# Two layers of cross-attention and top-two expert feed-forward with final normalisation

A Trainium2 kernel in raw Bass, and a series of changes to it. Each change is traced through the code, then its result is given.

The kernel writes one instruction stream per engine and orders the streams with counting semaphores alone. In each of two layers, `steps` walks `B + 2` steps over 16 batches. At any step the engines work on different batches: row statistics on Vector, normalisation and exponentials on Scalar, products on the Tensor engine into eight PSUM banks, and reciprocal square roots and scatters on Pool. A `Stage` gives each kind of work a semaphore with a fixed number of increments per batch, pair of batches or tile, and its `wait` turns a batch or tile number into a count; `hear` and `tell` mark single events. Pairs of batches are routed: `choose` takes the top two experts, `read_ranks` and `place` compute row numbers, and Pool scatters the rows to DRAM, where the expert loop works on tiles. Layer 1 first adds the weighted expert rows of layer 0, loaded into the four slots of `ob`, to `x`.

## The inputs

The reference program's inputs, by name, type and shape:

~~~text
x: float32 [16, 128, 128]
ctx_512: float32 [16, 77, 64]
g_xattn: float32 [2]
g_ffn: float32 [2]
L0_xattn_Wq: float32 [128, 128]
L0_xattn_Wkv: float32 [256, 64]
L0_xattn_Wo: float32 [128, 128]
L0_ffn_gate_w: float32 [128, 8]
L0_ffn_w1: float32 [8, 128, 512]
L0_ffn_w2: float32 [8, 512, 128]
L1_xattn_Wq: float32 [128, 128]
L1_xattn_bq: float32 [128]
L1_xattn_Wk: float32 [64, 128]
L1_xattn_bk: float32 [128]
L1_xattn_Wv: float32 [64, 128]
L1_xattn_bv: float32 [128]
L1_xattn_Wo: float32 [128, 128]
L1_xattn_bo: float32 [128]
L1_ffn_Wr: float32 [8, 128]
L1_ffn_br: float32 [8]
L1_ffn_W1: float32 [8, 512, 128]
L1_ffn_b1: float32 [8, 512]
L1_ffn_W2: float32 [8, 128, 512]
L1_ffn_b2: float32 [8, 128]
L1_ffn_gamma: float32 [128]
L1_ffn_beta: float32 [128]
~~~

## The kernel

This version passes the check below. Parts that the changes do not touch are left out, as marked.

~~~python
from contextlib import ExitStack
import concourse.bass as bass
from concourse import mybir
F32 = mybir.dt.float32
I32 = mybir.dt.int32
U32 = mybir.dt.uint32
BF16 = mybir.dt.bfloat16
ALU = mybir.AluOpType
ACT = mybir.ActivationFunctionType
AX = mybir.AxisListType
P = 128
B = 16
D = 128
T = 128
KL = 77
C = 64
H = 16
HD = D // H
E = 8
F = 512
FC = F // P
EPS = 1e-5
SCALE = HD ** -0.5
NTOK = B * T
NPAIR = 2 * NTOK
REGION = P + NTOK
ROW = D + 1 + 8
NT = 39
UN = 4
G = 4
NC = 3
KC = 27
KS = 25
SL = 32
M = G * SL
W = NC * G * KC
VE = 4
ROOM = 4000
L_GROUPS = ((0, 2), (2, 6), (6, 10), (10, 14), (14, 16))
L_LOADS = ((0, 2), (2, 4), (4, 8), (8, 12), (12, 16))
L_ADDS = (2, 5, 7, 10, 13, 14, 15)
class Step:
    def __init__(self, c, i=None):
        self.c, self.i = c, i
    def back(self, n):
        return Step(self.c - n, self.i)
# ... lines 47 to 52 left out
    def slot(self, n):
        return self.c % n
class Stage:
    def __init__(self, sem, n, every=1, base=0):
        self.sem, self.n, self.every, self.base = sem, n, every, base
    def wait(self, eng, b, k=None):
        v = b.lap(self.every, self.n, self.base + (self.n if k is None else k))
        if not isinstance(v, int) or v > self.base:
            eng.wait_ge(self.sem, v)
# ... lines 62 to 65 left out
    def __getitem__(self, r):
        return self.sems[r]
    def wait(self, eng, b):
        r = b.slot(UN)
        v = b.lap(UN, self.per, self.per + self.done[r])
        if not isinstance(v, int) or v > self.done[r]:
            eng.wait_ge(self.sems[r], v)
# ... lines 73 to 75 left out
def build(nc, a, out):
    ctx = ExitStack()
    with ctx:
        def sb(name, shape, dt=F32):
            return ctx.enter_context(nc.sbuf_tensor(name, shape, dt))
        def sem(name):
            return ctx.enter_context(nc.semaphore(name))
# ... lines 83 to 114 left out
        fmv = sb("fmv", [P, 2, 2])
        frs = sb("frs", [P, 2, 4])
        xfT = sb("xfT", [P, 2 * T])
        lg = sb("lg", [P, 2, E])
# ... lines 119 to 125 left out
        w01 = sb("w01", [P, B * 2])
        w01g = sb("w01g", [P, B * 2])
        rk = sb("rk", [P, 2, E])
        pick = sb("pick", [P, 4, E])
# ... lines 130 to 162 left out
        lrs = sb("lrs", [P, 4, B])
        ident = sb("ident", [P, P])
        identb = sb("identb", [P, P], BF16)
        tri = sb("tri", [P, P], BF16)
        onesb = sb("onesb", [P, P], BF16)
        less = sb("less", [P, G, SL], BF16)
        keep = sb("keep", [M, NC, G * HD])
        keep_v = sb("keep_v", [M, NC, G, G * HD])
        of_head = sb("of_head", [P, 7 * G])
        rows = sb("rows", [P, G, G])
        mask = sb("mask", [P, G])
        wide = sb("wide", [P, 512], BF16)
        mhalf = sb("mhalf", [P, 4])
        iota8 = sb("iota8", [P, E])
        regoff = sb("regoff", [P, E])
        iota16 = sb("iota16", [P, B])
        iotat = sb("iotat", [P, NT])
        iotap = sb("iotap", [P, 1])
        tok = sb("tok", [P, B])
        altbase = sb("altbase", [P, NT])
        region7 = sb("region7", [P, E])
        first_row = sb("first_row", [P, NT])
        preload = sb("preload", [P, 2])
        lt8 = sb("lt8", [P, E, E])
        zero_row = sb("zero_row", [P, ROW])
        g_in = sb("g_in", [P, 4])
        tg = sb("tg", [P, 4])
        gate = [sb(f"gate{l}", [P, E]) for l in range(2)]
        wq = [sb(f"wq{l}", [P, D]) for l in range(2)]
        wk = [sb(f"wk{l}", [C + 1, D]) for l in range(2)]
        wv = [sb(f"wv{l}", [C + 1, D]) for l in range(2)]
        wo = [sb(f"wo{l}", [P, D]) for l in range(2)]
        w_nat = sb("w_nat", [P, 2, D])
        wr_nat = sb("wr_nat", [E, D])
        wkv_nat = sb("wkv_nat", [P, 2, C])
        br = sb("br", [P, E])
        bo_in = sb("bo_in", [65, D])
        bo_res = sb("bo_res", [65, D])
        bo_hi = sb("bo_hi", [65, 2, D], BF16)
        bo_3 = sb("bo_3", [65, D], BF16)
        bq = sb("bq", [P, 1])
        bqs = sb("bqs", [P, 1])
        gam = sb("gam", [P, D])
        bet = sb("bet", [P, D])
        b1_in = sb("b1_in", [32, P])
        b1_cols = sb("b1_cols", [P, FC * E])
        b2_rows = kz[:, :, :, :].rearrange("p b c m -> p (b c m)")[:, 0:E * F]
        r_col = sb("r_col", [P, NT], I32)
        banks = ctx.enter_context(nc.psum_tensor("banks", [P, 8 * 512], F32))
        bank = [banks[:, 512 * i:512 * (i + 1)] for i in range(8)]
        xg_dram = nc.dram_tensor("xg_rows", [E * REGION, ROW], F32, kind="Internal").ap()
        o_dram = [nc.dram_tensor(f"o_rows{l}", [NPAIR + NT * P, D], F32, kind="Internal").ap() for l in range(2)]
        ld = {k: sem("ld_" + k) for k in
              ("x0", "x1", "x2", "x3", "ctx", "w0", "g0", "w1", "wa1", "wa2", "wb1", "wb2", "bias")}
        const = sem("const")
        own = {e: sem("own_" + e) for e in ("pool", "dve", "act", "pe")}
        told = {k: sem("m_" + k) for k in
                ("wide", "ident", "rows", "keep", "less", "consts", "tg", "wT", "w", "mask", "ones", "woT", "woS", "late", "w01g", "gate1", "gate1S", "cols",
                 "k0_0a", "k0_0d") + tuple(f"{k}{g}" for k in ("ctxT", "ctxS") for g in range(3)) + tuple(
                    f"{k}{l}_{g}" for l in range(2) for k, n in (("k", 3), ("kzd", 3), ("kza", 3))
                    for g in range(n)) + tuple(f"{k}{l}" for l in range(2) for k in ("count", "rowsT", "tiles", "gap", "gexp"))}
        def tell(eng, name):
            eng.sem_inc(told[name], 1)
        def hear(eng, name):
            eng.wait_ge(told[name], 1)
        def say(ins, name):
            ins.then_inc(told[name], 1)
        counts = {e: 0 for e in own}
        def linker(eng, name):
            def link(ins):
                counts[name] += 1
                ins.then_inc(own[name], 1)
                eng.wait_ge(own[name], counts[name])
            return link
        ONE = dict(cmb=2, ln1=2, xn=1, t1=1, c1=1, q=1, qe=1, sc=4, mx=2, mp=2, mt=1, mtc=1, st=4, ex=4,
                   pv=2, rc=2, wo=1, x2=1,
                   xt=1, xtc=1, id=3, wc=1, m1=1, act=FC, m2=1, oc=1)
        PAIR = dict(rs1=4, f1=4, rs2=4, f2=2, t2=1, c2=1, lg=1, f3=7, rk=1, f4=3, cu=2)
        both = {k: sem(f"s_{k}") for k in ONE | PAIR}
        per_tile = ("xt", "xtc", "id", "wc", "m1", "act", "m2", "oc")
        layers = [
            {k: Stage(both[k], n, 1, l * n * (NT if k in per_tile else 0 if k == "cmb" else B)) for k, n in ONE.items()}
            | {k: Stage(both[k], n, 2, l * n * (B // 2 - (k == "cu"))) for k, n in PAIR.items()}
            for l in range(2)]
        s_scaled, s_first = sem("s_scaled"), sem("s_first")
        l_row = [sem(f"l_row{g}") for g in range(len(L_LOADS))]
        l_sum, l_mv, l_rs = sem("l_sum"), sem("l_mv"), sem("l_rs")
# ... lines 250 to 260 left out
        SC_LAYER = 64 * B // 4
        block = ctx.enter_context(nc.Block())
        def apart(eng):
            eng.nop(nofuse=True)
        def seq(b):
            return slice(b.c * D, (b.c + 1) * D)
        def live(b):
            return 0 <= b.c < B
        def steps(step, more=lambda s: None):
            for s in range(B + 2):
                step(Step(s))
                more(s)
        def windows(ap, n):
            return bass.AP(ap.tensor, ap.offset, [ap.ap[0], [KL, n], [KS, NC], [1, KC]])
# ... lines 275 to 277 left out
        def k_rows(g):
            return slice(6 * g * KL, min(6 * g + 6, B) * KL)
        def by_group(ap, o):
            return ap[:, :].rearrange("p (g r) -> p g r", g=G)[:, :, o:o + G]
        def live_pair(b):
            return b.c % 2 == 1 and live(b)
        def chosen(s):
            if s.c >= B:
                return THIRD if s.c == B else None
            return s.back(6) if live_pair(s.back(6)) else None
        def placed(s):
            if s.c > B:
                return THIRD
            return s.back(7) if live_pair(s.back(7)) else None
        LAST, PRIOR, THIRD, FOURTH = Step(B - 1), Step(B - 3), Step(B - 5), Step(B - 7)
        LOGITS, COUNT = 2 * T, 2 * T + 2 * E
        def row(v):
            return v.rearrange("(o d) -> o d", o=1)
        LATE = [
# ... lines 297 to 308 left out
        def late_batch(s):
            return s + 1 if VE <= s + 1 < B and s >= 3 else None
        def tile_live(t):
            return t.i is not None or 0 <= t.c < NT
        @block.sync
        def _(sp):
            def load(dst, src, key):
                sp.dma_start(dst, src).then_inc(ld[key], 16)
# ... lines 317 to 337 left out
            def attention():
                S = layers[1]
                for c in range(B):
                    s = Step(c)
                    S["cmb"].wait(sp, s.back(UN))
                    for k in range(2):
                        sp.dma_start(ob[s.slot(UN)][:, k, :], o_dram[0][k * NTOK + c * T:k * NTOK + (c + 1) * T, :])\
                            .then_inc(s_ob[s.slot(UN)], 16)
            def load_tiles(l):
                S = layers[l]
# ... lines 348 to 375 left out
            def pair_rows(k, lo, hi):
                return o_dram[1][k * NTOK + lo * T:k * NTOK + hi * T, :].rearrange("(b p) d -> p b d", p=P)
# ... lines 378 to 389 left out
        def _(pool):
            link = linker(pool, "pool")
            def fill(out_, pattern, base, mult, keep=ALU.not_equal, value=1.0):
                link(pool.affine_select(out=out_, in_=out_, compare_op=keep, fill=value, base=base,
                                        pattern=pattern, channel_multiplier=mult))
# ... lines 395 to 409 left out
            for lo, hi, first in ((0, 1, 0), (1, NC, KC - KS)):
                part_ = keep[:, lo:hi, :].rearrange("p c (j d) -> p c j d", j=G)
                fill(part_, [[0, hi - lo], [-SL, G], [0, HD]], -first, 1, ALU.is_ge, 0.0)
                fill(part_, [[0, hi - lo], [SL, G], [0, HD]], KC - 1, -1, ALU.is_ge, 0.0)
            link(pool.tensor_copy(keep_v[:, :, :, :], keep[:, :, :].unsqueeze(2).to_broadcast([M, NC, G, G * HD])))
            link(pool.memset(kz[:, :, :, :].rearrange("p b c (j k) -> p (b c j) k", j=G)[:, :, KC:SL], 0.0))
            tell(pool, "keep")
            link(pool.memset(mhalf[:, :], -0.5))
            link(pool.tensor_copy(identb[:, :], ident[:, :]))
            pair = ident[:, :].rearrange("p (g a j) -> p g a j", g=G, a=8)
            four = of_head[:, 0:4 * G].rearrange("p (g j) -> p g j", g=G)
            two = of_head[:, 4 * G:6 * G].rearrange("p (g j) -> p g j", g=2)
# ... lines 422 to 424 left out
            link(pool.tensor_tensor(one, two[:, 0, :], two[:, 1, :], ALU.add))
            link(pool.memset(less[:, :, :], 0.0))
            link(pool.tensor_scalar(less[:, :, 0:KC], one.unsqueeze(2).to_broadcast([P, G, KC]), -1.0, None, ALU.mult))
            for r in range(2):
                link(pool.memset(mxp[r][:, :], 0.0))
            tell(pool, "less")
            def constants():
                link(pool.memset(bo_3[:, :], 0.0))
# ... lines 433 to 448 left out
                link(pool.tensor_copy(xfa[:, :, D], tok[:, :]))
                tell(pool, "consts")
            def rsqrt(stage_, b, out_, tmp, var, exp_):
                apart(pool)
# ... lines 453 to 455 left out
            def attention(l):
                S = layers[l]
# ... lines 458 to 470 left out
                def placed_rows(b):
                    S["f4"].wait(pool, b)
                    S["f2"].wait(pool, b)
                def deviations(b):
                    S["f1"].wait(pool, b)
                    rsqrt(S["rs2"], b, frs[:, :, 1], frs[:, :, 0], fmv[:, :, 1], mhalf[:, 0:2])
                    S["rs2"].wait(pool, b, 2)
                    pool.tensor_tensor(frs[:, :, 2], fmv[:, :, 0], frs[:, :, 1], ALU.mult).then_inc(S["rs2"].sem, 1)
                    S["rs2"].wait(pool, b, 3)
                    pool.tensor_scalar(frs[:, :, 3], frs[:, :, 2], -1.0, None, ALU.mult).then_inc(S["rs2"].sem, 1)
                def step(s):
                    b4, b8, b9 = (s.back(n) for n in (4, 8, 9))
                    if live_pair(b4):
                        deviations(b4)
                    if s.c == B:
                        placed_rows(FOURTH.back(2))
                        scatter(FOURTH.back(2), 1)
                    if s.c == B + 1:
                        scatter(FOURTH, 1)
                    if l == 1 and UN <= s.c + 3 < B:
                        n = Step(s.c + 3)
                        pool.wait_ge(s_scaled, n.c - UN + 1)
                        pool.tensor_tensor(x[:, seq(n)], ob[n.slot(UN)][:, 0, :], x[:, seq(n)], ALU.add)\
                            .then_inc(s_first, 1)
                    if live(s) and s.c % 2 == 0:
                        rs, of = S["rs1"], Step(s.c + 1)
                        eps_, r_, q_, nq = (rstd[:, k, :] for k in range(4))
                        two = mv[:, s.slot(UN):s.slot(UN) + 2, :]
                        S["ln1"].wait(pool, of)
                        S["xn"].wait(pool, s.back(1))
                        rsqrt(rs, of, r_, eps_, two[:, :, 1], mhalf[:, 0:2])
                        rs.wait(pool, of, 2)
                        pool.tensor_tensor(q_, two[:, :, 0], r_, ALU.mult).then_inc(rs.sem, 1)
                        rs.wait(pool, of, 3)
                        pool.tensor_scalar(nq, q_, -1.0, None, ALU.mult).then_inc(rs.sem, 1)
                    if placed(s):
                        counted(placed(s))
                    for b, js in ((b8, (0,)), (b9, (1,))):
                        if live_pair(b) and s.c < B:
                            placed_rows(b)
                            for j in js:
                                scatter(b, j)
# ... lines 513 to 518 left out
                def tail():
                    scatter(THIRD, 1)
                    deviations(LAST)
                    counted(PRIOR)
                    for b in (PRIOR, LAST):
                        placed_rows(b)
                        scatter(b, 0)
                        scatter(b, 1)
                return step, tail
            def scatter_tiles(l):
                S = layers[l]
# ... lines 530 to 540 left out
            def more(s):
                if s == 0:
                    constants()
# ... lines 544 to 566 left out
        def _(pe):
            link = linker(pe, "pe")
            def mm(out_, lhsT, rhs, start=True, stop=True):
                return pe.matmul(out_, lhsT, rhs, start=start, stop=stop)
            def tr(out_, in_, n, idn=ident):
                return pe.transpose(out_, in_, idn[0:n, 0:n])
            def unread(o, n):
                for _ in range(n):
                    mm(o, wide[:, 0:P], wide[:, 0:o.shape[1]])
            def keys(l, g, o, half=""):
                r = k_rows(g)
# ... lines 578 to 585 left out
            def kept(l, g):
                return ("kza0_0", "kzd0_0") if (l, g) == (0, 0) else ("kzd0_2",) if (l, g) == (0, 2) else (f"kza{l}_{g}",)
# ... lines 588 to 612 left out
            def more(l):
                def first(s):
                    if s == 0:
                        unread(bank[2][:, :], 4)
                    if s == 1:
                        for b in range(VE):
                            vals(0, b, bank[2][:, b * NC * G * HD:])
                def warm_up(s):
                    if s == 0:
                        unread(bank[2][:, :], 2)
                return first if l == 0 else warm_up
# ... lines 624 to 630 left out
            def attention(l):
                S = layers[l]
# ... lines 633 to 639 left out
                def upper_scores(b):
                    S["qe"].wait(pe, b)
                    if l == 0 and b.c == 0:
                        hear(pe, "woS")
                        pe.wait_ge(v_kept, VE)
                    if l == 1 and b.c == 0:
                        hear(pe, "gate1S")
# ... lines 647 to 686 left out
                def more_values(s):
                    if late_batch(s.c) is not None:
# ... lines 689 to 693 left out
                        if placed(s):
                            S["f4"].wait(pe, placed(s), 1)
                        vals(0, late_batch(s.c), bank[7][:, 288:])
                def weights(b):
# ... lines 698 to 716 left out
                def turn_rows(b, o):
                    S["f2"].wait(pe, b)
                    for j in range(2):
                        ins = tr(o[:, j * P:(j + 1) * P], xfa[:, b.c - 1 + j, 0:D], P)
# ... lines 721 to 735 left out
                def step(s):
# ... lines 737 to 762 left out
                    if live_pair(b5) and s.c < B:
                        if placed(s):
                            S["f4"].wait(pe, placed(s), 1)
                        if l == 0:
                            pe.wait_ge(v_kept, min(s.c + 1, B))
# ... lines 768 to 770 left out
                    if live_pair(b4):
# ... lines 772 to 775 left out
                        if placed(s):
                            S["f4"].wait(pe, placed(s), 1)
                        turn_rows(b4, bank[7])
                    if live(b1) and b1.c > 0:
                        upper_scores(b1)
                def tail():
                    weighted(LAST)
                    weights(LAST)
                    values(LAST, bank[5])
                    logits(PRIOR, bank[7])
                    project(LAST)
                    if l == 0:
                        pe.wait_ge(ld["w1"], 16 * len(LATE))
                        tr(bank[1][:, 0:E], wr_nat[:, :], E)
                        say(tr(bank[1][:, E:E + FC * E], b1_in[:, :], FC * E), "gate1")
                        for g, o in enumerate((3, 4, 0)):
                            keys(1, g, bank[o])
                    else:
                        pe.wait_ge(ld["wb1"], 16)
                        pe.wait_ge(ld["wb2"], 16)
                        for g in range(4):
                            turn(g)
                    ranks(PRIOR, Step(B - 1))
                    turn_rows(LAST, bank[6])
                    logits(LAST, bank[6])
                    if l == 0:
                        for b in range(8, 12):
                            vals(1, b, bank[5][:, (b - 8) * NC * G * HD:])
                    else:
                        for g in range(4, 6):
                            turn(g)
                    ranks(LAST, Step(B - 1))
                    for n, counted in enumerate((cum[:, :], mb[:, 0, :], mb[:, 1, :])):
                        ins = mm(bank[6][:, COUNT:COUNT + E], onesb[:, :], counted, n == 0, n == 2)
                    say(ins, f"count{l}")
                    if l == 0:
                        S["f4"].wait(pe, LAST, 1)
                        for b in range(12, B):
                            vals(1, b, bank[7][:, (b - 12) * NC * G * HD:])
                        pe.wait_ge(ld["wa1"], 16)
                        pe.wait_ge(ld["wa2"], 16)
                    else:
                        for g in range(6, 2 * E):
                            turn(g)
                return step, tail
            def experts(l):
                S = layers[l]
# ... lines 823 to 856 left out
            for l in range(2):
                S = layers[l]
# ... lines 859 to 875 left out
        def _(act):
# ... lines 877 to 879 left out
            def masked(l, g, js, src, half=""):
                hear(act, f"k{l}_{g}{half}")
                r = k_rows(g)
                for j in js:
                    dst, n = k_of(r, j)
                    link(act.activation(dst, windows(src[:, :], n), ACT.Identity,
                                        scale=mask[:, j:j + 1], bias=zero_row[:, 0:1]))
                tell(act, f"kza{l}_{g}")
            def set_up():
# ... lines 889 to 892 left out
                act.wait_ge(ld["g0"], 16 * 3)
                say(act.activation(tg[:, :], g_in[:, :], ACT.Tanh), "tg")
                hear(act, "rows")
                hear(act, "mask")
                masked(0, 0, (0, 1), bank[5], "a")
            def more(l):
                def first(s):
                    if s == 0:
                        hear(act, "woT")
                        say(copy(wo[0][:, :], bank[3][:, 0:P]), "woS")
                    if s == 1:
                        masked(0, 1, range(G), bank[6])
                return first if l == 0 else lambda s: None
# ... lines 906 to 909 left out
            def attention(l):
                S = layers[l]
                def exps(b, g, n):
                    S["st"].wait(act, b, n)
                    act.activation(probs[b.slot(2)][g][:, :], bank[(4, 5, 0, 1)[g]][0:M, 0:NC * T], ACT.Exp)\
                        .then_inc(S["ex"].sem, 1)
                def normed(s):
                    S["rs1"].wait(act, Step(s.c | 1))
                    S["t1"].wait(act, s.back(2))
                    r = s.slot(2)
                    act.activation(xn[r][:, :], x[:, seq(s)], ACT.Identity, scale=rstd[:, 1, r:r + 1],
                                   bias=rstd[:, 3, r:r + 1]).then_inc(S["xn"].sem, 1)
                def copied(b, o):
                    S["lg"].wait(act, b.back(2))
                    copy(xfT[:, :], o[:, 0:2 * P]).then_inc(S["c2"].sem, 1)
                def step(s):
                    b1, b2, b3, b4 = (s.back(n) for n in (1, 2, 3, 4))
                    if l == 1 and UN <= s.c + 3 < B:
                        n = Step(s.c + 3)
                        s_ob.wait(act, n)
                        rows0 = ob[n.slot(UN)][:, 0, :]
                        act.activation(rows0, rows0, ACT.Identity, scale=w01g[:, 2 * n.c:2 * n.c + 1],
                                       bias=zero_row[:, 0:1]).then_inc(s_scaled, 1)
                    if live(s) and s.c == 1:
                        normed(s)
                    if live(b1):
                        S["q"].wait(act, b1)
                        S["st"].wait(act, b3)
                        if l == 0:
                            ins = act.activation(q_s[b1.slot(2)][:, :], bank[5][:, NC * T:NC * T + P], ACT.Copy, scale=SCALE)
                        else:
                            ins = act.activation(q_s[b1.slot(2)][:, :], bank[5][:, NC * T:NC * T + P], ACT.Identity,
                                                 scale=SCALE, bias=bqs[:, :])
                        ins.then_inc(S["qe"].sem, 1)
                    if live(s) and s.c != 1:
                        normed(s)
                    if live(b2):
                        S["mt"].wait(act, b2)
                        S["st"].wait(act, b3)
                        copy(mxs[:, :], bank[3][:, W:W + T // 2].bitcast(BF16)).then_inc(S["mtc"].sem, 1)
                        if live_pair(b4) and b4.c < B - 3:
                            S["rs2"].wait(act, b4)
                            for j in range(2):
                                act.activation(xfa[:, b4.c - 1 + j, 0:D], x[:, seq(b4.back(1 - j))], ACT.Identity,
                                               scale=frs[:, j, 1:2], bias=frs[:, j, 3:4]).then_inc(S["f2"].sem, 1)
                        S["pv"].wait(act, b2.back(2))
                        exps(b2, 2, 1)
                        exps(b2, 3, 2)
                        if live(s):
                            S["t1"].wait(act, s)
                        exps(b2, 0, 3)
                        exps(b2, 1, 4)
                    if live(s):
                        S["t1"].wait(act, s)
                        S["q"].wait(act, b1)
                        copy(xnT[:, :], bank[4][:, NC * T:NC * T + P]).then_inc(S["c1"].sem, 1)
                    if live_pair(b4):
                        S["t2"].wait(act, b4)
                        copied(b4, bank[7])
                def tail():
                    if l == 0:
                        masked(1, 0, range(G), bank[3])
                    else:
                        for g in range(4):
                            turn(g)
                    S["t2"].wait(act, LAST)
                    copied(LAST, bank[6])
                    if l == 0:
                        masked(1, 1, range(G), bank[4])
                        masked(1, 2, range(G), bank[0])
                        hear(act, "gate1")
                        copy(gate[1][:, :], bank[1][:, 0:E])
                        say(copy(b1_cols[:, :], bank[1][:, E:E + FC * E]), "gate1S")
                    else:
                        for g in range(4, 2 * E):
                            turn(g)
                    hear(act, f"gap{l}")
                    say(act.activation(gexp[:, :], gap[:, :], ACT.Exp), f"gexp{l}")
                    if l == 0:
                        act.activation(preload[:, 0:1], zero_row[:, 0:1], ACT.Gelu_apprx_tanh)
                return step, tail
            def experts(l):
                S = layers[l]
                func = ACT.Gelu_apprx_tanh if l == 0 else ACT.Relu
                c_reg = [act.alloc_register(f"column{l}_{k}") for k in range(UN)]
                def step(s):
# ... lines 996 to 999 left out
                    t = s.back(1)
                    if tile_live(t):
                        S["m1"].wait(act, t)
                        S["m2"].wait(act, t.back(2))
                        bk, hid = bank[1 + t.slot(2)], hidT[t.slot(2)]
                        if l == 0:
                            act.activation(hid[:, :], bk[:, :], func).then_inc(S["act"].sem, FC)
                        else:
                            act.reg_load(c_reg[t.slot(UN)], r_col[0:1, bass.ds(t.at(1), 1)])
                            e4 = act.snap(c_reg[t.slot(UN)], min_val=0, max_val=(E - 1) * FC)
                            for c in range(FC):
                                act.activation(hid[:, c * P:(c + 1) * P], bk[:, c * P:(c + 1) * P], func,
                                               bias=b1_cols[:, bass.ds(e4 + c, 1)]).then_inc(S["act"].sem, 1)
                return step
            set_up()
            for l in range(2):
                if l == 1:
                    hear(act, "late")
                    hear(act, "w01g")
                step, tail = attention(l)
                steps(step, more(l))
                tail()
                if l == 1:
                    hear(act, "cols")
                    hear(act, "gate1S")
                pipeline(act, NT, 8, 1, experts(l))
                if l == 0:
                    act.activation(preload[:, 1:2], zero_row[:, 0:1], ACT.Exp)
            for n, (lo, hi) in enumerate(L_GROUPS):
                act.wait_ge(l_nq, n + 1)
                for b in range(lo, hi):
                    act.activation(nrm[:, b, :], mix[:, b, :], ACT.Identity, scale=lrs[:, 1, b:b + 1],
                                   bias=lrs[:, 3, b:b + 1]).then_inc(l_nrm, 1)
        @block.vector
        def _(_dve):
            dve = nc.vector
            link = linker(dve, "dve")
# ... lines 1037 to 1040 left out
            def masked(g, js, src, half=""):
                hear(dve, f"k0_{g}{half}")
                r = k_rows(g)
                for j in js:
                    dst, n = k_of(r, j)
                    link(dve.tensor_scalar(dst, windows(src[:, :], n), mask[:, j:j + 1], None, ALU.mult))
                tell(dve, f"kzd0_{g}")
            def values_kept(b, src):
# ... lines 1049 to 1053 left out
            def set_up():
# ... lines 1055 to 1057 left out
                link(dve.memset(ctxT[0:C, B * KL:B * KL + SL], 0.0))
                tell(dve, "ones")
                hear(dve, "wT")
                link(dve.tensor_copy(wk[0][0:C, :], bank[0][0:C, P:2 * P]))
                link(dve.tensor_copy(wq[0][:, :], bank[0][:, 0:P]))
                link(dve.tensor_copy(wv[0][0:C, :], bank[0][0:C, 2 * P:3 * P]))
                tell(dve, "w")
                hear(dve, "rows")
                link(dve.tensor_reduce(mask[:, :], rows[:, :, :], AX.X, ALU.max))
                tell(dve, "mask")
            def more(l):
                def first(s):
                    if s == 0:
                        masked(0, (2, 3), bank[0], "d")
                        hear(dve, "keep")
                    if s == 2:
                        masked(2, range(G), bank[7])
                    if s == 1:
                        dve.wait_ge(v_made, VE)
                        for b in range(VE):
                            values_kept(b, bank[2][:, b * NC * G * HD:])
                return first if l == 0 else lambda s: None
            def kept_from(batches, o, made):
                dve.wait_ge(v_made, made + len(batches))
                for n, b in enumerate(batches):
                    values_kept(b, o[:, n * NC * G * HD:])
            def late():
                link(dve.tensor_copy(bo_3[0:1, :], bo_in[0:1, :]))
                for p in (slice(32, 33), slice(64, 65)):
# ... lines 1087 to 1093 left out
                link(dve.tensor_scalar(bqs[:, :], bq[:, :], SCALE, None, ALU.mult))
                link(dve.tensor_scalar(gam[:, :], gam[:, :], tg[:, 3:4], None, ALU.mult))
                link(dve.tensor_scalar(bet[:, :], bet[:, :], tg[:, 3:4], None, ALU.mult))
                tell(dve, "late")
            def norm_stats(stage_, b, src, st_, mv_, k0):
                apart(dve)
# ... lines 1100 to 1103 left out
            def attention(l):
                S = layers[l]
                def stats_of(n):
                    if l == 1:
                        cm = S["cmb"]
                        if n.c < UN:
                            s_ob.wait(dve, n)
                            dve.scalar_tensor_tensor(x[:, seq(n)], ob[n.slot(UN)][:, 0, :], w01g[:, 2 * n.c:2 * n.c + 1],
                                                     x[:, seq(n)], ALU.mult, ALU.add).then_inc(cm.sem, 1)
                            cm.wait(dve, n, 1)
                        else:
                            dve.wait_ge(s_first, n.c - UN + 1)
                        dve.scalar_tensor_tensor(x[:, seq(n)], ob[n.slot(UN)][:, 1, :], w01g[:, 2 * n.c + 1:2 * n.c + 2],
                                                 x[:, seq(n)], ALU.mult, ALU.add).then_inc(cm.sem, 1 if n.c < UN else 2)
                        cm.wait(dve, n, 2)
                    elif n.c % 4 == 0:
                        dve.wait_ge(ld[f"x{n.c // 4}"], 16)
                    S["rs1"].wait(dve, Step((n.c | 1) - UN))
                    norm_stats(S["ln1"], n, x[:, seq(n)], stats[n.slot(2)][:, :], mv[:, n.slot(UN), :], 0)
                def maxima(b):
                    r = b.slot(2)
                    S["mp"].wait(dve, b.back(2))
                    for n, g in enumerate((2, 0)):
                        S["sc"].wait(dve, b, 2 * n + 2)
                        two = banks[:, 512 * g:512 * (g + 2)].rearrange("p (i w) -> p i w", i=2)[:, :, 0:W]
                        dve.tensor_reduce(mx[r][:, G * g:G * (g + 2)].rearrange("p (i j) -> p i j", i=2),
                                          two.rearrange("p i (j k) -> p i j k", j=G), AX.X, ALU.max)\
                            .then_inc(S["mx"].sem, 1)
                    m = mx[r][:, :].rearrange("p (i j) -> p i j", i=G)
                    hi = by_group(mxp[r], 0)
                    S["mx"].wait(dve, b)
                    S["mt"].wait(dve, b.back(2))
                    if l == 0 and b.c == 0:
                        hear(dve, "less")
                    dve.tensor_copy(hi, m).then_inc(S["mp"].sem, 1)
                    S["mp"].wait(dve, b, 1)
                    dve.tensor_tensor(by_group(mxp[r], G), m, hi, ALU.subtract).then_inc(S["mp"].sem, 1)
# ... lines 1141 to 1147 left out
                def choose(b):
                    f3, first = S["f3"], b.c - 1
                    taken_ = xfa[:, first:first + 2, D + 1:D + 3].bitcast(U32)
                    if l == 0 and b.c == 1:
                        hear(dve, "consts")
                    f3.wait(dve, b, 1)
                    for j in range(2):
                        dve.max(top[:, first + j, :], lg[:, j, :]).then_inc(f3.sem, 1)
                    f3.wait(dve, b, 3)
                    for j in range(2):
                        dve.max_index(xfa[:, first + j, D + 1:D + 9].bitcast(U32), top[:, first + j, :], lg[:, j, :])\
                            .then_inc(f3.sem, 1)
                    f3.wait(dve, b, 5)
                    S["f4"].wait(dve, b.back(2))
                    ohv = oh[:, :, :].rearrange("p (j k) e -> p j k e", k=2)
                    dve.tensor_tensor(ohv, iota8[:, :].unsqueeze(1).unsqueeze(1).to_broadcast([P, 2, 2, E]),
                                      taken_.unsqueeze(3).to_broadcast([P, 2, 2, E]), ALU.is_equal).then_inc(f3.sem, 1)
                    f3.wait(dve, b, 6)
                    S["cu"].wait(dve, b.back(2))
                    dve.tensor_tensor(mb[:, :, :], ohv[:, :, 0, :], ohv[:, :, 1, :], ALU.add).then_inc(f3.sem, 1)
                def read_ranks(b):
                    S["rk"].wait(dve, b)
                    dve.tensor_tensor(rk[:, :, :], bank[7][:, 272:288].rearrange("p (j e) -> p j e", j=2),
                                      bc3(regoff[:, :], 2), ALU.add).then_inc(S["f4"].sem, 1)
                def place(b):
                    f4, c = S["f4"], b.c
                    f4.wait(dve, b, 1)
                    dve.tensor_tensor(pick[:, :, :].rearrange("p (j k) e -> p k j e", k=2),
                                      oh[:, :, :].rearrange("p (j k) e -> p k j e", k=2),
                                      rk[:, :, :].unsqueeze(1).to_broadcast([P, 2, 2, E]), ALU.mult)\
                        .then_inc(f4.sem, 1)
                    f4.wait(dve, b, 2)
                    with nc.allow_low_precision(reason="row numbers, exact in float32 and int32"):
                        dve.tensor_reduce(slots[:, c - 1:c + 1, :].rearrange("p j k -> p (j k)"), pick[:, :, :],
                                          AX.X, ALU.add).then_inc(f4.sem, 1)
                def divided(b, o):
                    rc = S["rc"]
                    S["pv"].wait(dve, b, 1)
                    dve.reciprocal(den[:, :], bank[6][:, T:2 * T]).then_inc(rc.sem, 1)
                    rc.wait(dve, b, 1)
                    S["wo"].wait(dve, b.back(1))
                    S["pv"].wait(dve, b, 2)
                    dve.tensor_tensor(ons[:, :], o[:, 0:T], den[:, :], ALU.mult).then_inc(rc.sem, 1)
                def residual(b):
                    S["wo"].wait(dve, b)
                    dve.scalar_tensor_tensor(x[:, seq(b)], bank[6][:, 2 * T:3 * T], tg[:, l:l + 1], x[:, seq(b)],
                                             ALU.mult, ALU.add).then_inc(S["x2"].sem, 1)
                def row_stats(b):
                    f1 = S["f1"]
                    S["x2"].wait(dve, b)
                    S["f2"].wait(dve, b.back(2))
                    S["rs2"].wait(dve, b.back(2))
                    for j in range(2):
                        dve.bn_stats(fstats[:, j, :], x[:, seq(b.back(1 - j))]).then_inc(f1.sem, 1)
                    for j in range(2):
                        f1.wait(dve, b, j + 1)
                        dve.bn_aggr(fmv[:, j, :], fstats[:, j, :]).then_inc(f1.sem, 1)
                def step(s):
                    b2, b3 = s.back(2), s.back(3)
                    if s.c == 0:
                        stats_of(s)
                        stats_of(Step(1))
                    if live(b2):
                        maxima(b2)
                    if live(b3):
                        S["pv"].wait(dve, b3)
                        divided(b3, bank[6])
                    if placed(s):
                        if chosen(s):
                            S["lg"].wait(dve, chosen(s))
                        read_ranks(placed(s))
                        if s.c > B:
                            place(placed(s))
                    if s.c == B + 1:
                        normalised(PRIOR)
                    if chosen(s):
                        read_logits(chosen(s), bank[7])
                    if l == 0 and late_batch(s.c - 1) is not None:
                        dve.wait_ge(v_made, late_batch(s.c - 1) + 1)
                        if live_pair(s.back(5)):
                            S["c2"].wait(dve, s.back(5))
                        values_kept(late_batch(s.c - 1), bank[7][:, 288:])
                    if live(Step(s.c + 2)):
                        stats_of(Step(s.c + 2))
                    if live(b3):
                        if l == 0 and b3.c == 0:
                            hear(dve, "tg")
                        residual(b3)
                    if live_pair(b3):
                        row_stats(b3)
                    if placed(s) and s.c <= B:
                        place(placed(s))
                    if chosen(s):
                        choose(chosen(s))
                def normalised(b):
                    S["rs2"].wait(dve, b, 2)
                    for j in range(2):
                        dve.tensor_scalar(xfa[:, b.c - 1 + j, 0:D], x[:, seq(b.back(1 - j))], fmv[:, j, 0:1],
                                          frs[:, j, 1:2], ALU.subtract, ALU.mult).then_inc(S["f2"].sem, 1)
                def tail():
                    divided(LAST, bank[5])
                    S["lg"].wait(dve, PRIOR)
                    read_logits(PRIOR, bank[7])
                    residual(LAST)
                    row_stats(LAST)
                    choose(PRIOR)
                    normalised(LAST)
                    read_ranks(PRIOR)
                    place(PRIOR)
                    read_logits(LAST, bank[6])
                    choose(LAST)
                    read_ranks(LAST)
                    place(LAST)
                return step, tail
            def route(l):
# ... lines 1263 to 1290 left out
                if l == 1:
                    link(ts(r_col[:, :], t_ec[:, :], float(FC), None, ALU.mult))
                    tell(dve, "cols")
            def gate_gaps(l):
                link(dve.tensor_tensor(gap[:, :], top[:, :, 1], top[:, :, 0], ALU.subtract))
# ... lines 1296 to 1303 left out
            def experts(l):
                S = layers[l]
# ... lines 1306 to 1351 left out
            for l in range(2):
# ... lines 1353 to 1356 left out
                S = layers[l]
# ... lines 1358 to 1364 left out
                else:
                    dve.wait_ge(ld["bias"], 16)
                    dve.wait_ge(w_copied, E)
                pipeline(dve, NT, 8, 2, experts(l))
# ... lines 1369 to 1404 left out
NAMES = ["x", "ctx_512", "g_xattn", "g_ffn", "L0_xattn_Wq", "L0_xattn_Wkv", "L0_xattn_Wo", "L0_ffn_gate_w", "L0_ffn_w1",
# ... lines 1406 to 1408 left out
def kernel(**inputs):
# ... lines 1410 to 1415 left out
    for name in NAMES:
        v = _np.ascontiguousarray(inputs[name])
        arrays[f"in_{name}"] = v
        args[name] = nc.dram_tensor(f"in_{name}", v.shape, _mybir.dt.from_np(v.dtype), kind="ExternalInput").ap()
    out = nc.dram_tensor("out_0", (B, T, D), _mybir.dt.float32, kind="ExternalOutput").ap()
# ... lines 1421 to 1424 left out
~~~

## The check

Each version is built for the chip and then run in the instruction-level simulator with its race detector on. The run must end, and the outputs must be finite and agree with the reference within bounds. A version can fail by a data race (a PSUM bank conflict among them), a semaphore race, a deadlock, NaN or inf, wrong values, a read of memory that it has not written, or a refusal by the build. The simulator fills memory that was never written with NaN and refuses most reads of bytes that still belong to an earlier tile.

## Change 1, to the kernel above

~~~diff
--- before.py
+++ after.py
@@ -491,7 +491,7 @@
                         n = Step(s.c + 3)
                         pool.wait_ge(s_scaled, n.c - UN + 1)
                         pool.tensor_tensor(x[:, seq(n)], ob[n.slot(UN)][:, 0, :], x[:, seq(n)], ALU.add)\
-                            .then_inc(s_first, 1)
+                            .then_inc(S["cmb"].sem, 1)
                     if live(s) and s.c % 2 == 0:
                         rs, of = S["rs1"], Step(s.c + 1)
                         eps_, r_, q_, nq = (rstd[:, k, :] for k in range(4))
@@ -1216,8 +1216,7 @@
                         if chosen(s):
                             S["lg"].wait(dve, chosen(s))
                         read_ranks(placed(s))
-                        if s.c > B:
-                            place(placed(s))
+                        place(placed(s))
                     if s.c == B + 1:
                         normalised(PRIOR)
                     if chosen(s):
@@ -1235,8 +1234,6 @@
                         residual(b3)
                     if live_pair(b3):
                         row_stats(b3)
-                    if placed(s) and s.c <= B:
-                        place(placed(s))
                     if chosen(s):
                         choose(chosen(s))
                 def normalised(b):
~~~

The Pool add in layer 1 now increments the `cmb` semaphore in place of `s_first`, and the Vector stream calls `place` directly after `read_ranks` at every step. Two things are to be checked: whether every value of `s_first` and `cmb` that `stats_of` waits for is reached by the matching increments, and whether `oh` and `rk` hold the placed pair's data when `place` reads them.

For batch 4, `dve.wait_ge(s_first, n.c - UN + 1)` asks for 1, and the Pool add was the line that raised `s_first`; Vector stalls there in step 2. `cmb` counts two per batch, so batch 2's `cm.wait(dve, n, 1)` asks for 5, meant for its first `scalar_tensor_tensor`. Pool's add for batch 4 stands in its step 1, behind `s_scaled` at 1 and step 0's `ln1` wait for batch 1. The scaling needs the `ob` load, which SP issues once batch 0 has brought `cmb` to 2, and Scalar's step 0, which waits for `rs1` of batches 0 and 1 and `t1` of batch 0. No printed wait on that chain is for batch 2, so Pool's increment can be the fifth and release the wait while the first product is still being written to `x`. The Trainium skill's "VectorE: DVE Perf Modes" page says that same-engine reads after writes need a semaphore.

For `oh` and `rk`, `choose` runs one step ahead of `place`, and `place` waits for `f4` from `read_ranks`; both hold. The stall would show only when every engine stands still. Pool's increment still executes before that, so the semaphore race is met first.

Verdict: it fails with a semaphore race.

Result: the version failed with a semaphore race.

~~~text
SemaphoreRace: Pool (I-1738) increments semaphore 172:s_cmb from 8 to 9 and is not ordered after DVE (I-12819)'s wait for it >= 5, which can be met by DVE (I-12817) (incremented it to 5) and also by this update: on hardware the wait may pass after either.
~~~

## Change 2, to the kernel above

~~~diff
--- before.py
+++ after.py
@@ -951,7 +951,7 @@
                             S["rs2"].wait(act, b4)
                             for j in range(2):
                                 act.activation(xfa[:, b4.c - 1 + j, 0:D], x[:, seq(b4.back(1 - j))], ACT.Identity,
-                                               scale=frs[:, j, 1:2], bias=frs[:, j, 3:4]).then_inc(S["f2"].sem, 1)
+                                               scale=frs[:, j, 1:2], bias=frs[:, j, 2:3]).then_inc(S["f2"].sem, 1)
                         S["pv"].wait(act, b2.back(2))
                         exps(b2, 2, 1)
                         exps(b2, 3, 2)
@@ -1015,7 +1015,6 @@
             for l in range(2):
                 if l == 1:
                     hear(act, "late")
-                    hear(act, "w01g")
                 step, tail = attention(l)
                 steps(step, more(l))
                 tail()
@@ -1216,8 +1215,7 @@
                         if chosen(s):
                             S["lg"].wait(dve, chosen(s))
                         read_ranks(placed(s))
-                        if s.c > B:
-                            place(placed(s))
+                        place(placed(s))
                     if s.c == B + 1:
                         normalised(PRIOR)
                     if chosen(s):
@@ -1235,8 +1233,6 @@
                         residual(b3)
                     if live_pair(b3):
                         row_stats(b3)
-                    if placed(s) and s.c <= B:
-                        place(placed(s))
                     if chosen(s):
                         choose(chosen(s))
                 def normalised(b):
~~~

The Scalar engine's write of `xfa` takes its bias from column 2 of `frs`, its wait on `w01g` before layer 1 is removed, and `place` directly follows `read_ranks`. Two things are to be checked: whether the `frs` column used as bias holds the term that normalisation must add, and whether the write of `w01g` is still ordered before the Scalar engine's scaling of `ob` reads it.

In `deviations`, `rsqrt` leaves the reciprocal deviation in column 1 of `frs`, the next instruction writes mean times that into column 2, and the last writes its negative into column 3. The Scalar engine waits for all four counts of `rs2`, so both columns are complete when it reads. `ACT.Identity` computes scale times input plus bias. With `frs[:, j, 2:3]` the result is (x + mean) · r, where `normalised` on Vector computes (x − mean) · r. Every row written here is off by 2 · mean · r, in pairs 1 to 11 of both layers, since the guard is `b4.c < B - 3`. These `xfa` rows are both scattered to the experts and turned for the router logits, so the outputs carry wrong values.

The first Scalar read of `w01g` is for batch 4, behind `s_ob.wait(act, n)`. SP issues that load after `S["cmb"].wait(sp, s.back(UN))`, which needs both Vector products of batch 0, and these already use `w01g`. That chain keeps the table ahead of the scaling. In `step`, `place` still follows its own pair's `choose` by one step.

Verdict: it gives wrong values.

Result: the version gave wrong values.

~~~text
output 0 (16, 128, 128): relative error 1.771e-01 (under 2e-2 is asked for); farthest at (9, 76, 88): 1.177353024482727 for -1.1718952655792236
~~~

## Change 3, to the kernel above

~~~diff
--- before.py
+++ after.py
@@ -1216,8 +1216,7 @@
                         if chosen(s):
                             S["lg"].wait(dve, chosen(s))
                         read_ranks(placed(s))
-                        if s.c > B:
-                            place(placed(s))
+                        place(placed(s))
                     if s.c == B + 1:
                         normalised(PRIOR)
                     if chosen(s):
@@ -1235,8 +1234,6 @@
                         residual(b3)
                     if live_pair(b3):
                         row_stats(b3)
-                    if placed(s) and s.c <= B:
-                        place(placed(s))
                     if chosen(s):
                         choose(chosen(s))
                 def normalised(b):
~~~

The Vector stream now calls `place` directly after `read_ranks` at every step, where before it did so only past step `B` and otherwise after `row_stats`. Two things are to be checked: whether `oh` and `rk` hold the placed pair's data when `place` reads them, and whether every `f4` count that `place` waits for comes from instructions issued ahead of it.

`chosen` takes `s.back(6)` and `placed` takes `s.back(7)`, so below step 16 pair b is chosen at step b + 6 and placed at b + 7, and the next pair overwrites `oh` at b + 8. At step 16 the placed pair is 9 and the chosen one 11, and `choose` stands after the new `place` in the stream. Step 17 and `tail` place their pairs as before. `f3.wait(dve, b, 6)` inside `choose` waits for `oh` to be written, and the next write of `oh` waits for the earlier pair's whole `f4`. `rk` is written by `read_ranks` just ahead, behind `S["rk"].wait(dve, b)`. Both tensors hold the placed pair's data.

`f4` takes three counts per pair: one from `read_ranks`, one from the product into `pick`, one from the reduction into `slots`. `place` waits for the first and the second, each raised by the instruction directly before the wait on the same queue, so it depends on nothing in `residual` or `row_stats`. Eight pairs still give 24, layer 1's base, and Pool's `placed_rows` still waits for all three before it scatters.

Verdict: it passes the check.

Result: the version passed the check.
